# Rescheduling of the attention phase: expert-bias sums moved to another PSUM bank and split in two, filler matmuls removed, engine queues reordered

A Trainium2 kernel in raw Bass, reviewed for correctness before it was run.

## The reference

~~~python
import numpy as np
import jax
import jax.numpy as jnp
def _softmax(x, axis=-1):
    return jax.nn.softmax(x, axis=axis)
def _gelu(x):
    return jax.nn.gelu(x, approximate=True)
def _silu(x):
    return jax.nn.silu(x)
def _sigmoid(x):
    return jax.nn.sigmoid(x)
def _layernorm(x, axis=-1, eps=1e-05):
    m = jnp.mean(x, axis=axis, keepdims=True)
    v = jnp.var(x, axis=axis, keepdims=True)
    return (x - m) / jnp.sqrt(v + eps)
def _scatter_add(tgt, idx, src, axis=0):
    return tgt.at[idx].add(src)
def _segment_sum(src, seg, n):
    return jax.ops.segment_sum(src, seg, n)
kernel_name = 'mk_metaformer_d1_conv_nchw256_r4_eb007f'
def setup_inputs(seed: int=0):
    np.random.seed(seed)
    _w = jnp.asarray
    def _rec_inputs():
        import jax
        import jax.numpy as jnp
        _gk = jax.random.key(seed)
        x = -0.0005207 + 1.001 * jax.random.normal(jax.random.fold_in(_gk, 1), (2, 64, 16, 16), jnp.float32)
        return x
    x = _rec_inputs()
    def _L0_conv_setup():
        import jax, jax.numpy as jnp
        import numpy as np
        NUM_HEADS = 8
        AREA = 4
        EPS = 1e-05
        def _conv1x1(x, w):
            return jnp.einsum('bchw,oc->bohw', x, w)
        def _bn(y, g, b, m, v):
            s = g / jnp.sqrt(v + EPS)
            return y * s[None, :, None, None] + (b - m * s)[None, :, None, None]
        key = jax.random.key(seed)
        ks = jax.random.split(key, 16)
        B, C, H, W = (2, 64, 16, 16)
        d = {}
        d['x'] = jax.random.normal(ks[0], (B, C, H, W), jnp.float32)
        d['w_qk'] = jax.random.normal(ks[1], (2 * C, C), jnp.float32) * 0.06
        d['g_qk'] = jax.random.uniform(ks[2], (2 * C,), jnp.float32, 0.5, 1.5)
        d['b_qk'] = jax.random.normal(ks[3], (2 * C,), jnp.float32) * 0.1
        d['m_qk'] = jax.random.normal(ks[4], (2 * C,), jnp.float32) * 0.1
        d['v_qk'] = jax.random.uniform(ks[5], (2 * C,), jnp.float32, 0.5, 1.5)
        d['w_v'] = jax.random.normal(ks[6], (C, C), jnp.float32) * 0.06
        d['g_v'] = jax.random.uniform(ks[7], (C,), jnp.float32, 0.5, 1.5)
        d['b_v'] = jax.random.normal(ks[8], (C,), jnp.float32) * 0.1
        d['m_v'] = jax.random.normal(ks[9], (C,), jnp.float32) * 0.1
        d['v_v'] = jax.random.uniform(ks[10], (C,), jnp.float32, 0.5, 1.5)
        d['w_p'] = jax.random.normal(ks[11], (C, C), jnp.float32) * 0.06
        d['g_p'] = jax.random.uniform(ks[12], (C,), jnp.float32, 0.5, 1.5)
        d['b_p'] = jax.random.normal(ks[13], (C,), jnp.float32) * 0.1
        d['m_p'] = jax.random.normal(ks[14], (C,), jnp.float32) * 0.1
        d['v_p'] = jax.random.uniform(ks[15], (C,), jnp.float32, 0.5, 1.5)
        return d
    _L0_conv_all = _L0_conv_setup()
    _L0_conv_in = {k: v for k, v in _L0_conv_all.items() if k in ('w_qk', 'g_qk', 'b_qk', 'm_qk', 'v_qk', 'w_v', 'g_v', 'b_v', 'm_v', 'v_v', 'w_p', 'g_p', 'b_p', 'm_p', 'v_p')}
    del _L0_conv_all
    def _L0_ffn_setup():
        import jax, jax.numpy as jnp
        import numpy as np
        TOP_K = 2
        LN_EPS = 1e-05
        key = jax.random.key(seed)
        ks = jax.random.split(key, 8)
        B, S, D, E, H = (16, 256, 64, 8, 256)
        x = jax.random.normal(ks[0], (B, S, D), dtype=jnp.float32)
        Wr = jax.random.normal(ks[1], (D, E), dtype=jnp.float32) * 0.1
        br = jnp.zeros((E,), dtype=jnp.float32)
        ln_g = jnp.ones((E, D), dtype=jnp.float32)
        ln_b = jnp.zeros((E, D), dtype=jnp.float32)
        W1 = jax.random.normal(ks[2], (E, D, H), dtype=jnp.float32) * (1.0 / np.sqrt(D))
        b1 = jnp.zeros((E, H), dtype=jnp.float32)
        W2 = jax.random.normal(ks[3], (E, H, D), dtype=jnp.float32) * (1.0 / np.sqrt(H))
        b2 = jnp.zeros((E, D), dtype=jnp.float32)
        return {'x': x, 'Wr': Wr, 'br': br, 'ln_g': ln_g, 'ln_b': ln_b, 'W1': W1, 'b1': b1, 'W2': W2, 'b2': b2}
    _L0_ffn_all = _L0_ffn_setup()
    _L0_ffn_in = {k: v for k, v in _L0_ffn_all.items() if k in ('Wr', 'br', 'ln_g', 'ln_b', 'W1', 'b1', 'W2', 'b2')}
    del _L0_ffn_all
    return {'x': x, 'L0_conv_w_qk': _L0_conv_in['w_qk'], 'L0_conv_g_qk': _L0_conv_in['g_qk'], 'L0_conv_b_qk': _L0_conv_in['b_qk'], 'L0_conv_m_qk': _L0_conv_in['m_qk'], 'L0_conv_v_qk': _L0_conv_in['v_qk'], 'L0_conv_w_v': _L0_conv_in['w_v'], 'L0_conv_g_v': _L0_conv_in['g_v'], 'L0_conv_b_v': _L0_conv_in['b_v'], 'L0_conv_m_v': _L0_conv_in['m_v'], 'L0_conv_v_v': _L0_conv_in['v_v'], 'L0_conv_w_p': _L0_conv_in['w_p'], 'L0_conv_g_p': _L0_conv_in['g_p'], 'L0_conv_b_p': _L0_conv_in['b_p'], 'L0_conv_m_p': _L0_conv_in['m_p'], 'L0_conv_v_p': _L0_conv_in['v_p'], 'L0_ffn_Wr': _L0_ffn_in['Wr'], 'L0_ffn_br': _L0_ffn_in['br'], 'L0_ffn_ln_g': _L0_ffn_in['ln_g'], 'L0_ffn_ln_b': _L0_ffn_in['ln_b'], 'L0_ffn_W1': _L0_ffn_in['W1'], 'L0_ffn_b1': _L0_ffn_in['b1'], 'L0_ffn_W2': _L0_ffn_in['W2'], 'L0_ffn_b2': _L0_ffn_in['b2']}
def reference(x, L0_conv_w_qk, L0_conv_g_qk, L0_conv_b_qk, L0_conv_m_qk, L0_conv_v_qk, L0_conv_w_v, L0_conv_g_v, L0_conv_b_v, L0_conv_m_v, L0_conv_v_v, L0_conv_w_p, L0_conv_g_p, L0_conv_b_p, L0_conv_m_p, L0_conv_v_p, L0_ffn_Wr, L0_ffn_br, L0_ffn_ln_g, L0_ffn_ln_b, L0_ffn_W1, L0_ffn_b1, L0_ffn_W2, L0_ffn_b2):
    import jax
    import jax.numpy as jnp
    def _L0_conv_ref(x, w_qk, g_qk, b_qk, m_qk, v_qk, w_v, g_v, b_v, m_v, v_v, w_p, g_p, b_p, m_p, v_p):
        import jax, jax.numpy as jnp
        import numpy as np
        NUM_HEADS = 8
        AREA = 4
        EPS = 1e-05
        def _conv1x1(x, w):
            return jnp.einsum('bchw,oc->bohw', x, w)
        def _bn(y, g, b, m, v):
            s = g / jnp.sqrt(v + EPS)
            return y * s[None, :, None, None] + (b - m * s)[None, :, None, None]
        B, C, H, W = x.shape
        N = H * W
        hd = C // NUM_HEADS
        qk = _bn(_conv1x1(x, w_qk), g_qk, b_qk, m_qk, v_qk)
        qk = qk.reshape(B, 2 * C, N).transpose(0, 2, 1)
        vv = _bn(_conv1x1(x, w_v), g_v, b_v, m_v, v_v)
        vv = vv.reshape(B, C, N).transpose(0, 2, 1)
        Ba, Na = (B * AREA, N // AREA)
        qk = qk.reshape(Ba, Na, 2 * C)
        vv = vv.reshape(Ba, Na, C)
        q, k = (qk[..., :C], qk[..., C:])
        q = q.reshape(Ba, Na, NUM_HEADS, hd).transpose(0, 2, 3, 1)
        k = k.reshape(Ba, Na, NUM_HEADS, hd).transpose(0, 2, 3, 1)
        v = vv.reshape(Ba, Na, NUM_HEADS, hd).transpose(0, 2, 3, 1)
        scale = hd ** (-0.5)
        attn = jnp.einsum('bhdi,bhdj->bhij', q, k) * scale
        attn = jax.nn.softmax(attn, axis=-1)
        out = jnp.einsum('bhdj,bhij->bihd', v, attn)
        out = out.reshape(B, N, C).reshape(B, H, W, C).transpose(0, 3, 1, 2)
        return _bn(_conv1x1(out, w_p), g_p, b_p, m_p, v_p)
    def _L0_ffn_ref(x, Wr, br, ln_g, ln_b, W1, b1, W2, b2):
        import jax, jax.numpy as jnp
        import numpy as np
        TOP_K = 2
        LN_EPS = 1e-05
        B, S, D = x.shape
        N = B * S
        xt = x.reshape(N, D)
        logits = xt @ Wr + br
        probs = jax.nn.softmax(logits, axis=-1)
        top_p, top_idx = jax.lax.top_k(probs, TOP_K)
        weights = top_p / top_p.sum(axis=-1, keepdims=True)
        mu = xt.mean(axis=-1, keepdims=True)
        var = ((xt - mu) ** 2).mean(axis=-1, keepdims=True)
        xn = (xt - mu) * jax.lax.rsqrt(var + LN_EPS)
        xe = xn[None, :, :] * ln_g[:, None, :] + ln_b[:, None, :]
        h = jax.nn.gelu(jnp.einsum('end,edh->enh', xe, W1) + b1[:, None, :], approximate=False)
        y = jnp.einsum('enh,ehd->end', h, W2) + b2[:, None, :]
        y_tok = jnp.transpose(y, (1, 0, 2))
        sel = jnp.take_along_axis(y_tok, top_idx[:, :, None], axis=1)
        out = (weights[:, :, None] * sel).sum(axis=1)
        return out.reshape(B, S, D)
    def _gn(v, G=32, eps=1e-05):
        B_, C_, H_, W_ = v.shape
        g = v.reshape(B_, G, C_ // G, H_, W_)
        m = jnp.mean(g, axis=(2, 3, 4), keepdims=True)
        s = jnp.var(g, axis=(2, 3, 4), keepdims=True)
        return ((g - m) / jnp.sqrt(s + eps)).reshape(v.shape)
    def _ln_c(v, eps=1e-06):
        m = jnp.mean(v, axis=1, keepdims=True)
        s = jnp.var(v, axis=1, keepdims=True)
        return (v - m) / jnp.sqrt(s + eps)
    def _ln_t(v, eps=1e-05):
        m = jnp.mean(v, axis=-1, keepdims=True)
        s = jnp.var(v, axis=-1, keepdims=True)
        return (v - m) / jnp.sqrt(s + eps)
    def _to_tokens(v):
        B_, C_, H_, W_ = v.shape
        return v.reshape(B_, C_, H_ * W_).transpose(0, 2, 1)
    def _from_tokens(t, like):
        B_, C_, H_, W_ = like.shape
        return t.transpose(0, 2, 1).reshape(B_, C_, H_, W_)
    x = x + _L0_conv_ref(_ln_c(x), L0_conv_w_qk, L0_conv_g_qk, L0_conv_b_qk, L0_conv_m_qk, L0_conv_v_qk, L0_conv_w_v, L0_conv_g_v, L0_conv_b_v, L0_conv_m_v, L0_conv_v_v, L0_conv_w_p, L0_conv_g_p, L0_conv_b_p, L0_conv_m_p, L0_conv_v_p)
    t = _to_tokens(x)
    t = t + _L0_ffn_ref(_ln_t(t), L0_ffn_Wr, L0_ffn_br, L0_ffn_ln_g, L0_ffn_ln_b, L0_ffn_W1, L0_ffn_b1, L0_ffn_W2, L0_ffn_b2)
    x = _from_tokens(t, x)
    return x
_drawn_inputs = setup_inputs
def setup_inputs(seed=0):
    import zlib
    import numpy as np
    out = dict(_drawn_inputs(seed))
    spreads = {'L0_ffn_br': (0.0, 0.1),
     'L0_ffn_ln_g': (1.0, 0.2),
     'L0_ffn_ln_b': (0.0, 0.1),
     'L0_ffn_b1': (0.0, 0.1),
     'L0_ffn_b2': (0.0, 0.1)}
    factors = {'L0_conv_b_qk': 7.008,
     'L0_conv_m_qk': 15.698,
     'L0_conv_v_qk': 18.074,
     'L0_conv_g_qk': 6.104}
    for name, (base, spread) in spreads.items():
        noise = np.random.default_rng([zlib.crc32(name.encode()), seed]).standard_normal(out[name].shape)
        drawn = base * np.exp(spread * noise) if base else spread * noise
        out[name] = jnp.asarray(drawn.astype(out[name].dtype))
    for name, factor in factors.items():
        out[name] = (out[name] * factor).astype(out[name].dtype)
    return out
~~~

## The kernel before

This version passed the check below.

~~~python
from contextlib import ExitStack
import numpy as np
import concourse.bass as bass
from concourse import mybir
F32 = mybir.dt.float32
F32R = mybir.dt.float32r
BF16 = mybir.dt.bfloat16
U32 = mybir.dt.uint32
ALU = mybir.AluOpType
ACT = mybir.ActivationFunctionType
AX = mybir.AxisListType
P = 128
B, C, N = 2, 64, 256
HEADS, HD = 8, 8
AREAS = 4
T = N // AREAS
HALVES = 2
NH = N // HALVES
AH = AREAS // HALVES
HP = HEADS // 2
E, HID = 8, 256
CH = E * HID // P
CE = HID // P
EP = E // 2
EPS_BN, EPS_C, EPS_T = 1e-5, 1e-6, 1e-5
CENTER = N
MEAN_B = CENTER + P
IDENT = 0
MEAN_D = IDENT + P
HMASK = MEAN_D + 1
IOTA = HMASK + HEADS
NEGHALF = IOTA + E
QSCALE = NEGHALF + 4
FOLD = QSCALE + 8
NCONST = FOLD + C
GAMMA, BETA, MEAN, VAR = 0, 4, 8, 12
LNG = 16
LNB = LNG + E
B2 = LNB + E
B1 = B2 + EP
BR = B1 + CH
WR = BR + E
NPAR = WR + E
H_RING, G_RING = 3, 6
LAG = 2
NORM2_AT = 5
FILL = [8, 2, 8, 0, 0, 0]
WARM = 6
def metaformer(nc, x_split, x_double, consts, params, wqkv, wproj, w1, w2, out):
    ctx = ExitStack()
    with ctx:
        def sb(name, shape, dt=F32):
            return ctx.enter_context(nc.sbuf_tensor(name, shape, dt))
        def sem(name):
            return ctx.enter_context(nc.semaphore(name))
        xs = sb("xs", [P, N + P + B])
        xd = sb("xd", [P, B, N])
        cst = sb("cst", [P, NCONST])
        par = sb("par", [P, NPAR])
        wq = sb("wq", [P, 3, P])
        wp = sb("wp", [P, B, P])
        w1s = sb("w1s", [P, E * HID])
        w2s = sb("w2s", [P, CH, C])
        warm = sb("warm", [P, 512], BF16)
        xc = sb("xc", [P, N])
        sq = sb("sq", [P, N])
        vare = sb("vare", [P, HALVES, B])
        rstd = sb("rstd", [P, HALVES, B])
        rstdw = sb("rstdw", [P, HALVES, B, C])
        xn = sb("xn", [P, N])
        kaff = sb("kaff", [P, N])
        kmask = sb("kmask", [P, AREAS, HEADS, T])
        qblk = sb("qblk", [P, AREAS, B, T])
        vblk = sb("vblk", [P, AREAS * HP, 32])
        bnv = sb("bnv", [P, 4])
        bnr = sb("bnr", [P, 4])
        bnst0 = sb("bnst0", [P, 8])
        bnms = sb("bnms", [P, 4])
        bnst = sb("bnst", [P, 8])
        ptot = sb("ptot", [P, 1])
        xt = sb("xt", [P, B, N])
        rowmax = sb("rowmax", [P, 2, HEADS])
        sdif = sb("sdif", [P, 2, HEADS, T])
        prob = sb("prob", [P, 2, HEADS * T])
        rsum = sb("rsum", [P, AREAS, HEADS])
        rz = sb("rz", [P, AREAS, HEADS])
        rzw = sb("rzw", [P, AREAS, HEADS, P // HEADS])
        probT = sb("probT", [P, 2, HP, P])
        rzs = sb("rzs", [P, HALVES, AH * P])
        on = sb("on", [P, HALVES, AH, B, T])
        x1 = sb("x1", [P, HALVES, B, NH])
        xc2 = sb("xc2", [P, HALVES, B, NH])
        sq2 = sb("sq2", [P, HALVES, B, NH])
        var2 = sb("var2", [P, HALVES, 2, B])
        rstd2 = sb("rstd2", [P, HALVES, 2, B])
        rstdw2 = sb("rstdw2", [P, HALVES, B, P])
        xn2 = sb("xn2", [P, HALVES, B * NH])
        xr = sb("xr", [P, HALVES, B * NH], F32R)
        lgs = sb("lgs", [P, HALVES, B, E])
        lg = sb("lg", [P, HALVES, B, E])
        top = sb("top", [P, HALVES, B, 8])
        topi = sb("topi", [P, HALVES, B, 8], U32)
        dif = sb("dif", [P, HALVES, B])
        th = sb("th", [P, HALVES, B])
        g12 = sb("g12", [P, HALVES, 2, B])
        eq = sb("eq", [P, HALVES, 2, B, E])
        gate = sb("gate", [P, B, E, C])
        gateT = sb("gateT", [P, HALVES, EP, B * NH])
        w1hi = sb("w1hi", [P, E * HID], F32R)
        w1lo = sb("w1lo", [P, E * HID], F32R)
        w1g = sb("w1g", [P, 2, HID])
        cb = sb("cb", [P, CH])
        hg = sb("hg", [P, G_RING, B * NH])
        yg = sb("yg", [P, 2, B * NH])
        acc = sb("acc", [P, HALVES, B * NH])
        res = sb("res", [C, HALVES, B, NH])
        tiny = sb("tiny", [P, 1])
        bank = [ctx.enter_context(nc.psum_tensor(f"bank{i}", [P, 512], F32)) for i in range(8)]
        XC = [bank[7], bank[6]]
        VARB = [bank[5], bank[4]]
        RB = [bank[3], bank[2]]
        QP = [bank[0], bank[4]]
        KP = [bank[1], bank[5]]
        VP = [bank[7], bank[6]]
        S = [bank[0], bank[1]]
        BIAS = bank[2][:, 256:256 + CH]
        PT = [bank[2], bank[3]]
        OT = [bank[4], bank[5]]
        RZ = bank[6]
        MISC = bank[7]
        ROUT = [bank[4], bank[5]]
        GATE = [bank[4], bank[5]]
        H = [bank[0], bank[1], bank[2]]
        Y = [bank[3], bank[6]]
        FIN = [bank[4], bank[5]]
        ident = cst[:, IDENT:IDENT + P]
        (l_xs, l_cst, l_par, l_wq, l_wp, l_xd, l_w1a, l_w1b, l_w2) = (
            sem("l_" + n) for n in ("xs", "cst", "par", "wq", "wp", "xd", "w1a", "w1b", "w2"))
        stored = sem("stored")
        (p_xc, p_var, p_rb, p_q, p_k, p_v, p_pt, p_s, p_t, p_o, p_rz, p_cb, p_proj, p_xc2, p_var2,
         p_rb2, p_lg, p_gate, p_h, p_y, p_fin) = (sem("p_" + n) for n in (
            "xc", "var", "rb", "q", "k", "v", "ptot", "s", "t", "o", "rz", "cb", "proj", "xc2",
            "var2", "rb2", "lg", "gate", "h", "y", "fin"))
        (a_sq, a_q, a_v, a_p, a_pt, a_rzs, a_sq2, a_th, a_g) = (sem("a_" + n) for n in (
            "sq", "q", "v", "prob", "probT", "rzs", "sq2", "tanh", "gelu"))
        (v_xc, v_vare, v_xn, v_bn, v_kaff, v_kmask, v_ptot, v_xt, v_max, v_sub, v_sum, v_rz, v_on,
         v_x1, v_xc2, v_var2, v_xn2, v_hi, v_lo, v_lg, v_top, v_g12, v_eq, v_gate, v_gateT,
         v_cb, v_yg, v_acc, v_res, v_rstdw, v_rzw, v_rstdw2) = (sem("v_" + n) for n in (
            "xc", "vare", "xn", "bn", "kaff", "kmask", "ptot", "xt", "max", "sub", "sum", "rz",
            "on", "x1", "xc2", "var2", "xn2", "hi", "lo", "lg", "top", "g12", "eq", "gate",
            "gateT", "cb", "yg", "acc", "res", "rstdw", "rzw", "rstdw2"))
        (g_warm, g_zero, g_rstd, g_bnr, g_kmask, g_w1hi, g_w1g, g_w1lo, g_rstd2) = (
            sem("g_" + n) for n in (
                "warm", "zero", "rstd", "bnr", "kmask", "w1hi", "w1g", "w1lo", "rstd2"))
        block = ctx.enter_context(nc.Block())
        @block.sync
        def _(sp):
            sp.dma_start(xs[:, :], x_split).then_inc(l_xs, 16)
            sp.dma_start(par[:, :], params).then_inc(l_par, 16)
            sp.dma_start(cst[:, :], consts).then_inc(l_cst, 16)
            sp.dma_start(w1s[0:C, :], w1).then_inc(l_w1a, 16)
            sp.dma_start(wq[:, :, :], wqkv).then_inc(l_wq, 16)
            sp.dma_start(w1s[C:P, :], w1).then_inc(l_w1b, 16)
            sp.dma_start(wp[:, :, :], wproj).then_inc(l_wp, 16)
            sp.dma_start(xd[:, :, :], x_double).then_inc(l_xd, 16)
            sp.dma_start(w2s[:, :, :], w2).then_inc(l_w2, 16)
            for f in range(HALVES):
                sp.wait_ge(v_res, f + 1)
                sp.dma_start(out[f], res[:, f]).then_inc(stored, 16)
            sp.wait_ge(stored, 16 * HALVES)
        @block.gpsimd
        def _(pool):
            pool.memset(warm[:, :], 0.0).then_inc(g_warm, 1)
            pool.memset(qblk[:, :, :, :], 0.0).then_inc(g_zero, 1)
            pool.memset(vblk[:, :, :], 0.0).then_inc(g_zero, 1)
            pool.wait_ge(l_cst, 16)
            pool.wait_ge(v_bn, 1)
            pool.tensor_tensor(bnr[:, :], bnv[:, :], cst[:, NEGHALF:NEGHALF + 4], ALU.pow)\
                .then_inc(g_bnr, 1)
            for f in range(HALVES):
                pool.wait_ge(v_vare, f + 1)
                pool.tensor_tensor(rstd[:, f], vare[:, f], cst[:, NEGHALF:NEGHALF + B], ALU.pow)\
                    .then_inc(g_rstd, 1)
            pool.wait_ge(l_par, 16)
            pool.wait_ge(l_w1a, 16)
            pool.wait_ge(l_w1b, 16)
            def w1_hi(e):
                cols = slice(e * HID, (e + 1) * HID)
                pool.tensor_scalar(w1hi[:, cols], w1s[:, cols], par[:, LNG + e:LNG + e + 1], 1.0,
                                   ALU.mult, ALU.mult).then_inc(g_w1hi, 1)
            def w1_g(e):
                if e >= 2:
                    pool.wait_ge(g_w1lo, e - 1)
                cols = slice(e * HID, (e + 1) * HID)
                pool.tensor_scalar(w1g[:, e % 2], w1s[:, cols], par[:, LNG + e:LNG + e + 1], 1.0,
                                   ALU.mult, ALU.mult).then_inc(g_w1g, 1)
            def w1_lo(e):
                cols = slice(e * HID, (e + 1) * HID)
                pool.wait_ge(g_w1g, e + 1)
                pool.wait_ge(g_w1hi, e + 1)
                pool.tensor_tensor(w1lo[:, cols], w1g[:, e % 2], w1hi[:, cols].bitcast(F32),
                                   ALU.subtract).then_inc(g_w1lo, 1)
            def norm2(f):
                for i in range(2):
                    pool.wait_ge(v_var2, 2 * f + i + 1)
                    pool.tensor_tensor(rstd2[:, f, i], var2[:, f, i],
                                       cst[:, NEGHALF:NEGHALF + B], ALU.pow).then_inc(g_rstd2, 1)
            for a in range(1, AREAS, 2):
                pool.wait_ge(v_kaff, a // AH + 1)
                pool.tensor_tensor(
                    kmask[:, a], kaff[:, None, a * T:(a + 1) * T].broadcast_to((P, HEADS, T)),
                    cst[:, HMASK:HMASK + HEADS, None].broadcast_to((P, HEADS, T)), ALU.mult)\
                    .then_inc(g_kmask, 1)
            for e in range(E):
                w1_hi(e)
                w1_g(e)
                w1_lo(e)
                if e == NORM2_AT:
                    norm2(0)
            norm2(1)
        @block.scalar
        def _(act):
            act.wait_ge(g_warm, 1)
            act.activation(tiny[:, :], warm[:, 0:1], ACT.Exp)
            act.wait_ge(p_xc, 1)
            act.activation(sq[:, 0:NH], XC[0][:, 0:NH], ACT.Square).then_inc(a_sq, 1)
            act.wait_ge(v_xc, 1)
            act.activation(sq[:, NH:N], XC[1][:, 0:NH], ACT.Square).then_inc(a_sq, 1)
            act.wait_ge(v_bn, 5)
            act.wait_ge(g_zero, 2)
            for f in range(HALVES):
                act.wait_ge(p_q, f + 1)
                for b in range(B):
                    rows = slice(b * C, (b + 1) * C)
                    act.activation(qblk[rows, AH * f:AH * (f + 1), b, :],
                                   QP[f][rows, 0:NH].rearrange("p (a i) -> p a i", a=AH),
                                   ACT.Identity, bias=bnst[rows, 4:5], scale=bnst[rows, 0:1])\
                        .then_inc(a_q, 1)
                act.wait_ge(p_v, f + 1)
                for i in range(AH):
                    for h in range(2):
                        rows, cols = slice(h * T, (h + 1) * T), slice(16 * h, 16 * h + 16)
                        a = AH * f + i
                        act.activation(vblk[rows, HP * a:HP * (a + 1), cols],
                                       VP[f][i * T:(i + 1) * T, 0:P].rearrange("p (a c) -> p a c", c=32)[:, :, cols],
                                       ACT.Copy).then_inc(a_v, 1)
            def exp(a):
                act.wait_ge(v_sub, a + 1)
                if a >= 2:
                    act.wait_ge(p_t, a - 1)
                    act.wait_ge(v_sum, a - 1)
                act.activation(prob[:, a % 2, :], sdif[:, a % 2].rearrange("p h j -> p (h j)"),
                               ACT.Exp).then_inc(a_p, 1)
            def turned(a):
                act.wait_ge(p_t, a + 1)
                if a >= 2:
                    act.wait_ge(p_o, a - 1)
                act.activation(probT[:, a % 2].rearrange("p h i -> p (h i)"), PT[a % 2][:, :],
                               ACT.Copy).then_inc(a_pt, 1)
            def inverse_sums(f):
                act.wait_ge(p_rz, f + 1)
                act.activation(rzs[:, f, :], RZ[:, f * AH * P:(f + 1) * AH * P], ACT.Copy,
                               scale=bnst[:, 2:3]).then_inc(a_rzs, 1)
            def squares2(f):
                act.wait_ge(p_xc2, f + 1)
                act.activation(sq2[:, f].rearrange("p b n -> p (b n)"), MISC[:, 0:B * NH],
                               ACT.Square).then_inc(a_sq2, 1)
            def tanh(f):
                act.wait_ge(v_top, 5 * f + 5)
                act.activation(th[:, f, :], dif[:, f, :], ACT.Tanh, scale=0.5).then_inc(a_th, 1)
            def gelu(f, c):
                n = f * CH + c
                if n == 0:
                    act.wait_ge(v_cb, 1)
                act.wait_ge(p_h, n + 1)
                if n >= G_RING:
                    act.wait_ge(p_y, n - G_RING + 1)
                act.activation(hg[:, n % G_RING, :], H[n % H_RING][:, 0:B * NH], ACT.Gelu,
                               bias=cb[:, c:c + 1]).then_inc(a_g, 1)
            exp(0)
            exp(1)
            turned(0)
            turned(1)
            exp(2)
            inverse_sums(0)
            exp(3)
            turned(2)
            squares2(0)
            turned(3)
            inverse_sums(1)
            act.activation(tiny[:, :], warm[:, 0:1], ACT.Gelu)
            pieces = {(0, 4): lambda: tanh(0), (0, 5): lambda: squares2(1), (0, 13): lambda: tanh(1)}
            for f in range(HALVES):
                for c in range(CH):
                    if (f, c) in pieces:
                        pieces[f, c]()
                    gelu(f, c)
        @block.vector
        def _(dve):
            dve.wait_ge(l_par, 16)
            dve.tensor_scalar(bnv[:, :], par[:, VAR:VAR + 4], EPS_BN, None, ALU.add).then_inc(v_bn, 1)
            dve.wait_ge(p_xc, 2)
            dve.tensor_copy(xc[:, NH:N], XC[1][:, 0:NH]).then_inc(v_xc, 1)
            dve.wait_ge(a_sq, 1)
            dve.tensor_copy(xc[:, 0:NH], XC[0][:, 0:NH]).then_inc(v_xc, 1)
            dve.wait_ge(g_bnr, 1)
            dve.tensor_tensor(bnst0[:, 0:4], par[:, GAMMA:GAMMA + 4], bnr[:, :], ALU.mult)\
                .then_inc(v_bn, 1)
            for f in range(HALVES):
                dve.wait_ge(p_var, f + 1)
                dve.tensor_scalar(vare[:, f, :], VARB[f][:, 0:B], EPS_C, None, ALU.add)\
                    .then_inc(v_vare, 1)
            dve.wait_ge(v_bn, 2)
            dve.tensor_tensor(bnms[:, :], par[:, MEAN:MEAN + 4], bnst0[:, 0:4], ALU.mult)\
                .then_inc(v_bn, 1)
            dve.wait_ge(v_bn, 3)
            dve.tensor_tensor(bnst0[:, 4:8], par[:, BETA:BETA + 4], bnms[:, :], ALU.subtract)\
                .then_inc(v_bn, 1)
            dve.wait_ge(v_bn, 4)
            dve.wait_ge(l_cst, 16)
            dve.tensor_tensor(bnst[:, :], bnst0[:, :], cst[:, QSCALE:QSCALE + 8], ALU.mult)\
                .then_inc(v_bn, 1)
            dve.wait_ge(v_xc, 2)
            for f in range(HALVES):
                dve.wait_ge(g_rstd, f + 1)
                dve.tensor_copy(rstdw[:, f], rstd[:, f, :, None].broadcast_to((P, B, C))).then_inc(v_rstdw, 1)
            for f in range(HALVES):
                dve.wait_ge(p_rb, f + 1)
                dve.tensor_tensor(xn[:, f * NH:(f + 1) * NH], xc[:, f * NH:(f + 1) * NH],
                                  RB[f][:, 0:NH], ALU.mult).then_inc(v_xn, 1)
            dve.wait_ge(v_bn, 5)
            def k_affine(f):
                dve.wait_ge(p_k, f + 1)
                dve.tensor_scalar(kaff[:, f * NH:(f + 1) * NH], KP[f][:, 0:NH], bnst[:, 1:2],
                                  bnst[:, 5:6], ALU.mult, ALU.add).then_inc(v_kaff, 1)
            def k_masked(a):
                dve.wait_ge(v_kaff, a // AH + 1)
                dve.tensor_tensor(
                    kmask[:, a], kaff[:, None, a * T:(a + 1) * T].broadcast_to((P, HEADS, T)),
                    cst[:, HMASK:HMASK + HEADS, None].broadcast_to((P, HEADS, T)), ALU.mult)\
                    .then_inc(v_kmask, 1)
            def score_max(a):
                dve.wait_ge(p_s, a + 1)
                dve.tensor_reduce(rowmax[:, a % 2, :], S[a % 2][:, :].rearrange("p (h j) -> p h j", h=HEADS),
                                  AX.X, ALU.max).then_inc(v_max, 1)
            def score_sub(a):
                dve.wait_ge(v_max, a + 1)
                if a >= 2:
                    dve.wait_ge(a_p, a - 1)
                dve.tensor_tensor(sdif[:, a % 2], S[a % 2][:, :].rearrange("p (h j) -> p h j", h=HEADS),
                                  rowmax[:, a % 2, :, None].broadcast_to((P, HEADS, T)),
                                  ALU.subtract).then_inc(v_sub, 1)
            def prob_sum(a):
                dve.wait_ge(a_p, a + 1)
                dve.tensor_reduce(rsum[:, a, :], prob[:, a % 2, :].rearrange("p (h j) -> p h j", h=HEADS),
                                  AX.X, ALU.add).then_inc(v_sum, 1)
            def prob_inverse(f):
                areas = slice(AH * f, AH * (f + 1))
                dve.wait_ge(v_sum, AH * (f + 1))
                dve.reciprocal(rz[:, areas, :], rsum[:, areas, :]).then_inc(v_rz, 1)
                dve.wait_ge(v_rz, f + 1)
                dve.tensor_copy(rzw[:, areas].rearrange("p a h r -> p (a h) r"),
                                rz[:, areas, :].rearrange("p a h -> p (a h)")[:, :, None]
                                .broadcast_to((P, AH * HEADS, P // HEADS))).then_inc(v_rzw, 1)
            def normalise(f):
                dve.wait_ge(p_o, AH * (f + 1))
                dve.wait_ge(a_rzs, f + 1)
                dve.tensor_tensor(on[:, f].rearrange("p a b i -> p (a b i)"), OT[f][:, 0:AH * P],
                                  rzs[:, f, :], ALU.mult).then_inc(v_on, 1)
            def residual(f):
                dve.wait_ge(p_proj, f + 1)
                dve.wait_ge(v_xt, 1)
                dve.scalar_tensor_tensor(out=x1[:, f], in0=MISC[:, 0:B * NH].rearrange("p (b n) -> p b n", b=B),
                                         scalar=bnst[:, 3:4], in1=xt[:, :, f * NH:(f + 1) * NH],
                                         op0=ALU.mult, op1=ALU.add).then_inc(v_x1, 1)
            def centred2(f):
                dve.wait_ge(a_sq2, f + 1)
                dve.tensor_copy(xc2[:, f].rearrange("p b n -> p (b n)"), MISC[:, 0:B * NH])\
                    .then_inc(v_xc2, 1)
            def variance2(f):
                dve.wait_ge(p_var2, f + 1)
                dve.tensor_scalar(var2[:, f, 0, :], ROUT[f][:, 0:B], 1.0 + EPS_T, EPS_T * EPS_T,
                                  ALU.mult, ALU.add).then_inc(v_var2, 1)
                dve.tensor_scalar(var2[:, f, 1, :], ROUT[f][:, 0:B], EPS_T, None, ALU.add)\
                    .then_inc(v_var2, 1)
            def spread2(f):
                dve.wait_ge(g_rstd2, 2 * f + 1)
                dve.tensor_copy(rstdw2[:, f], rstd2[:, f, 0, :, None].broadcast_to((P, B, P)))\
                    .then_inc(v_rstdw2, 1)
            def normed2(f):
                dve.wait_ge(p_rb2, f + 1)
                dve.wait_ge(v_xc2, f + 1)
                dve.tensor_tensor(xn2[:, f, :], xc2[:, f].rearrange("p b n -> p (b n)"),
                                  MISC[:, 0:B * NH], ALU.mult).then_inc(v_xn2, 1)
                dve.wait_ge(v_xn2, f + 1)
                dve.tensor_copy(xr[:, f, :], xn2[:, f, :]).then_inc(v_hi, 1)
                dve.wait_ge(v_hi, f + 1)
                dve.tensor_tensor(xr[C:P, f, :], xn2[C:P, f, :], xr[C:P, f, :].bitcast(F32),
                                  ALU.subtract).then_inc(v_lo, 1)
            def router(f):
                dve.wait_ge(p_lg, f + 1)
                dve.wait_ge(g_rstd2, 2 * f + 2)
                dve.tensor_tensor(lgs[:, f], ROUT[f][:, 64:64 + B * E].rearrange("p (b e) -> p b e", b=B),
                                  rstd2[:, f, 1, :, None].broadcast_to((P, B, E)), ALU.mult)\
                    .then_inc(v_lg, 1)
                dve.wait_ge(v_lg, 2 * f + 1)
                dve.tensor_tensor(lg[:, f], lgs[:, f], par[:, None, BR:BR + E].broadcast_to((P, B, E)),
                                  ALU.add).then_inc(v_lg, 1)
                dve.wait_ge(v_lg, 2 * f + 2)
                for b in range(B):
                    dve.max(top[:, f, b, :], lg[:, f, b, :]).then_inc(v_top, 1)
                dve.wait_ge(v_top, 5 * f + 2)
                for b in range(B):
                    dve.max_index(topi[:, f, b, :], top[:, f, b, :], lg[:, f, b, :]).then_inc(v_top, 1)
                dve.tensor_tensor(dif[:, f, :], top[:, f, :, 0], top[:, f, :, 1], ALU.subtract)\
                    .then_inc(v_top, 1)
                dve.wait_ge(v_top, 5 * f + 5)
                for i in range(2):
                    dve.tensor_tensor(eq[:, f, i], cst[:, None, IOTA:IOTA + E].broadcast_to((P, B, E)),
                                      topi[:, f, :, i:i + 1].broadcast_to((P, B, E)), ALU.is_equal)\
                        .then_inc(v_eq, 1)
            def gates(f):
                dve.wait_ge(a_th, f + 1)
                dve.tensor_scalar(g12[:, f, 0, :], th[:, f, :], 0.5, 0.5, ALU.mult, ALU.add)\
                    .then_inc(v_g12, 1)
                dve.tensor_scalar(g12[:, f, 1, :], th[:, f, :], -0.5, 0.5, ALU.mult, ALU.add)\
                    .then_inc(v_g12, 1)
                dve.wait_ge(v_g12, 2 * f + 2)
                for i in range(2):
                    dve.wait_ge(v_eq, 4 * f + 2)
                    dve.tensor_tensor(eq[:, f, i], eq[:, f, i],
                                      g12[:, f, i, :, None].broadcast_to((P, B, E)), ALU.mult)\
                        .then_inc(v_eq, 1)
                dve.wait_ge(v_eq, 4 * f + 4)
                if f == 1:
                    dve.wait_ge(p_gate, 2)
                dve.tensor_tensor(gate[:, :, :, :], eq[:, f, 0, :, :, None].broadcast_to((P, B, E, C)),
                                  eq[:, f, 1, :, :, None].broadcast_to((P, B, E, C)), ALU.add)\
                    .then_inc(v_gate, 1)
            def gates_turned(f, i):
                dve.wait_ge(p_gate, 2 * f + i + 1)
                dve.tensor_copy(gateT[:, f, 2 * i:2 * i + 2, :].rearrange("p e n -> p (e n)"),
                                GATE[f][:, :]).then_inc(v_gateT, 1)
            def mix(f, p):
                n = f * EP + p
                dve.wait_ge(p_y, f * CH + 2 * CE * (p + 1))
                dve.wait_ge(v_gateT, 2 * f + p // 2 + 1)
                dst = acc[:, f, :] if p == 0 else yg[:, p % 2, :]
                dve.scalar_tensor_tensor(out=dst, in0=Y[n % 2][:, 0:B * NH], scalar=par[:, B2 + p:B2 + p + 1],
                                         in1=gateT[:, f, p, :], op0=ALU.add, op1=ALU.mult)\
                    .then_inc(v_yg, 1)
                dve.wait_ge(v_yg, n + 1)
                if p > 0:
                    if p > 1:
                        dve.wait_ge(v_acc, f * (EP - 1) + p - 1)
                    dve.tensor_tensor(acc[:, f, :], acc[:, f, :], yg[:, p % 2, :], ALU.add)\
                        .then_inc(v_acc, 1)
            def result(f):
                dve.wait_ge(p_fin, f + 1)
                dve.tensor_tensor(res[:, f].rearrange("p b n -> p (b n)"), FIN[f][0:C, 0:B * NH],
                                  x1[0:C, f].rearrange("p b n -> p (b n)"), ALU.add).then_inc(v_res, 1)
            k_affine(0)
            k_masked(0)
            k_affine(1)
            k_masked(2)
            score_max(0)
            score_max(1)
            score_sub(0)
            score_sub(1)
            dve.wait_ge(p_cb, 1)
            dve.tensor_tensor(cb[:, :], BIAS, par[:, B1:B1 + CH], ALU.add).then_inc(v_cb, 1)
            dve.wait_ge(p_pt, 1)
            dve.tensor_scalar(ptot[:, :], MISC[:, 384:385], bnst[:, 3:4], bnst[:, 7:8], ALU.mult, ALU.add)\
                .then_inc(v_ptot, 1)
            prob_sum(0)
            dve.wait_ge(l_xd, 16)
            dve.wait_ge(v_ptot, 1)
            dve.tensor_scalar(xt[:, :, :].rearrange("p b n -> p (b n)"), xd[:, :, :].rearrange("p b n -> p (b n)"),
                              ptot[:, 0:1], None, ALU.add).then_inc(v_xt, 1)
            prob_sum(1)
            prob_inverse(0)
            score_max(2)
            score_sub(2)
            normalise(0)
            score_max(3)
            residual(0)
            score_sub(3)
            prob_sum(2)
            centred2(0)
            variance2(0)
            prob_sum(3)
            prob_inverse(1)
            spread2(0)
            normed2(0)
            normalise(1)
            router(0)
            residual(1)
            gates(0)
            gates_turned(0, 0)
            centred2(1)
            variance2(1)
            gates_turned(0, 1)
            mix(0, 0)
            spread2(1)
            normed2(1)
            mix(0, 1)
            router(1)
            mix(0, 2)
            gates(1)
            mix(0, 3)
            gates_turned(1, 0)
            gates_turned(1, 1)
            result(0)
            for p in range(EP):
                mix(1, p)
            result(1)
        @block.tensor
        def _(pe):
            def keep_warm(n, scratch):
                for _ in range(n):
                    pe.matmul(scratch[:, :], warm[:, 0:P], warm[:, :], start=True, stop=True)
            def expert_bias(c0, c1):
                if c0 == 0:
                    pe.wait_ge(l_w1a, 16)
                    pe.wait_ge(l_par, 16)
                for c in range(c0, c1):
                    e = c // CE
                    mm = pe.matmul(BIAS[:, c:c + 1], w1s[0:C, c * P:(c + 1) * P],
                                   par[0:C, LNB + e:LNB + e + 1], start=True, stop=True)
                if c1 == CH:
                    mm.then_inc(p_cb, 1)
            pe.wait_ge(g_warm, 1)
            keep_warm(WARM, bank[0])
            pe.wait_ge(l_xs, 16)
            for f in range(HALVES):
                pe.matmul(XC[f][:, 0:NH], xs[:, CENTER:CENTER + P], xs[:, f * NH:(f + 1) * NH],
                          start=True, stop=True).then_inc(p_xc, 1)
            for f in range(HALVES):
                pe.wait_ge(a_sq, f + 1)
                pe.matmul(VARB[f][:, 0:B], sq[:, f * NH:(f + 1) * NH], xs[:, MEAN_B:MEAN_B + B],
                          start=True, stop=True).then_inc(p_var, 1)
            keep_warm(FILL[0], bank[0])
            pe.wait_ge(l_cst, 16)
            for f in range(HALVES):
                pe.wait_ge(v_rstdw, f + 1)
                pe.transpose(RB[f][:, 0:NH], rstdw[:, f].rearrange("p b c -> p (b c)"), ident)\
                    .then_inc(p_rb, 1)
            keep_warm(FILL[1], bank[0])
            pe.wait_ge(l_wq, 16)
            for f in range(HALVES):
                pe.wait_ge(v_xn, f + 1)
                x_f = xn[:, f * NH:(f + 1) * NH]
                if f == 1:
                    pe.wait_ge(v_vare, 2)
                pe.matmul(KP[f][:, 0:NH], wq[:, 1, :], x_f, start=True, stop=True).then_inc(p_k, 1)
                pe.matmul(QP[f][:, 0:NH], wq[:, 0, :], x_f, start=True, stop=True).then_inc(p_q, 1)
                if f == 0:
                    pe.wait_ge(v_xc, 2)
                    pe.wait_ge(a_sq, 2)
                mm = pe.matmul(VP[f][:, 0:P], x_f, wq[:, 2, :], start=True, stop=True)
                mm.then_inc(p_v, 1)
            def scores(a):
                if a < 2:
                    pe.wait_ge(a_q, 2 * B if a == 1 and AH == 1 else B)
                    pe.wait_ge(v_kaff, 1)
                if a >= 2:
                    pe.wait_ge(a_q, 2 * B)
                    pe.wait_ge(v_sub, a - 1)
                pe.wait_ge(g_kmask if a % 2 else v_kmask, a // 2 + 1)
                pe.matmul(S[a % 2][:, :], qblk[:, a].rearrange("p b i -> p (b i)"),
                          kmask[:, a].rearrange("p h j -> p (h j)"), start=True, stop=True)\
                    .then_inc(p_s, 1)
            def turn(a):
                pe.wait_ge(a_p, a + 1)
                if a < 2:
                    pe.wait_ge(v_xn, 2)
                    pe.wait_ge(v_cb, 1)
                else:
                    pe.wait_ge(a_pt, a - 1)
                for h in range(HP):
                    mm = pe.transpose(PT[a % 2][:, h * P:(h + 1) * P], prob[:, a % 2, h * P:(h + 1) * P], ident)
                mm.then_inc(p_t, 1)
            def attend(a):
                f, i = a // AH, a % AH
                pe.wait_ge(a_pt, a + 1)
                pe.wait_ge(a_v, 2 * AH * (f + 1))
                if a == 0:
                    pe.wait_ge(a_q, 2 * B)
                    pe.wait_ge(v_kaff, 2)
                for h in range(HP):
                    mm = pe.matmul(OT[f][32 * h:32 * h + 32, i * P:(i + 1) * P], vblk[:, a * HP + h, :],
                                   probT[:, a % 2, h, :], start=True, stop=True)
                mm.then_inc(p_o, 1)
            def inverse_rows(f):
                pe.wait_ge(v_rzw, f + 1)
                if f == 0:
                    pe.wait_ge(a_v, 2 * AH * HALVES)
                else:
                    pe.wait_ge(a_rzs, 1)
                for a in range(AH * f, AH * (f + 1)):
                    mm = pe.transpose(RZ[:, a * P:(a + 1) * P], rzw[:, a].rearrange("p h r -> p (h r)"), ident)
                mm.then_inc(p_rz, 1)
            def shift_of_v():
                pe.wait_ge(l_wp, 16)
                pe.wait_ge(v_bn, 5)
                pe.wait_ge(a_v, 2 * AH)
                pe.matmul(MISC[:, 384:385], wp[:, 0, :], bnst[:, 6:7], start=True, stop=True)\
                    .then_inc(p_pt, 1)
            def project(f):
                pe.wait_ge(v_on, f + 1)
                if f == 0:
                    pe.wait_ge(v_ptot, 1)
                else:
                    pe.wait_ge(v_xn2, 1)
                for b in range(B):
                    mm = pe.matmul(MISC[:, b * NH:(b + 1) * NH], wp[:, b, :], on[:, f, :, b, :],
                                   start=True, stop=True)
                mm.then_inc(p_proj, 1)
            def centre2(f):
                pe.wait_ge(v_x1, f + 1)
                pe.matmul(MISC[:, 0:B * NH], xs[:, CENTER:CENTER + P],
                          x1[:, f].rearrange("p b n -> p (b n)"), start=True, stop=True).then_inc(p_xc2, 1)
            def var2_rows(f):
                pe.wait_ge(a_sq2, f + 1)
                for b in range(B):
                    mm = pe.matmul(ROUT[f][:, b:b + 1], sq2[:, f, b, :], cst[:, MEAN_D:MEAN_D + 1],
                                   start=True, stop=True)
                mm.then_inc(p_var2, 1)
            def spread2(f):
                pe.wait_ge(v_rstdw2, f + 1)
                pe.wait_ge(v_xc2, f + 1)
                for b in range(B):
                    mm = pe.transpose(MISC[:, b * NH:(b + 1) * NH], rstdw2[:, f, b, :], ident)
                mm.then_inc(p_rb2, 1)
            def logits(f):
                pe.wait_ge(v_xc2, f + 1)
                pe.wait_ge(v_var2, 2 * f + 2)
                for b in range(B):
                    mm = pe.matmul(ROUT[f][:, 64 + b * E:64 + (b + 1) * E], xc2[:, f, b, :],
                                   par[:, WR:WR + E], start=True, stop=True)
                mm.then_inc(p_lg, 1)
            def gate_rows(f, i):
                if i == 0:
                    pe.wait_ge(v_gate, f + 1)
                else:
                    pe.wait_ge(v_gateT, 2 * f + 1)
                for p in range(2 * i, 2 * i + 2):
                    for b in range(B):
                        mm = pe.transpose(GATE[f][:, ((p % 2) * B + b) * NH:((p % 2) * B + b + 1) * NH],
                                          gate[:, b, 2 * p:2 * p + 2, :].rearrange("p e c -> p (e c)"), ident)
                mm.then_inc(p_gate, 1)
            def hidden(f, c):
                n = f * CH + c
                e = c // CE
                if f == 0 and c % CE == 0:
                    pe.wait_ge(g_w1hi, e + 1)
                    pe.wait_ge(g_w1lo, e + 1)
                if c == 0:
                    pe.wait_ge(v_lo, f + 1)
                if n >= H_RING:
                    pe.wait_ge(a_g, n - H_RING + 1)
                pe.matmul(H[n % H_RING][:, 0:B * NH], w1hi[:, c * P:(c + 1) * P], xr[:, f, :],
                          start=True, stop=False)
                pe.matmul(H[n % H_RING][:, 0:B * NH], w1lo[:, c * P:(c + 1) * P], xr[:, f, :],
                          start=False, stop=True).then_inc(p_h, 1)
            def expert_out(f, c):
                n = f * CH + c
                e, half = c // CE, c % CE
                pair = f * EP + e // 2
                if n == 0:
                    pe.wait_ge(l_w2, 16)
                if c % (2 * CE) == 0 and pair >= 2:
                    pe.wait_ge(v_yg, pair - 1)
                if n == 2 * CE:
                    pe.wait_ge(a_rzs, 2)
                pe.wait_ge(a_g, n + 1)
                rows = slice(C * (e % 2), C * (e % 2) + C)
                pe.matmul(Y[pair % 2][rows, 0:B * NH], w2s[:, c, :], hg[:, n % G_RING, :],
                          start=(half == 0), stop=(half == CE - 1)).then_inc(p_y, 1)
            def sum_rows(f):
                pe.wait_ge(v_acc, (EP - 1) * (f + 1))
                pe.wait_ge(v_gateT, 2 * f + 2)
                pe.matmul(FIN[f][0:C, 0:B * NH], cst[:, FOLD:FOLD + C], acc[:, f, :], start=True, stop=True)\
                    .then_inc(p_fin, 1)
            scores(0)
            scores(1)
            shift_of_v()
            expert_bias(0, CH)
            keep_warm(FILL[2], bank[3])
            turn(0)
            scores(2)
            turn(1)
            scores(3)
            keep_warm(FILL[3], bank[5])
            attend(0)
            attend(1)
            inverse_rows(0)
            keep_warm(FILL[4], bank[5])
            project(0)
            turn(2)
            centre2(0)
            turn(3)
            var2_rows(0)
            attend(2)
            attend(3)
            inverse_rows(1)
            logits(0)
            keep_warm(FILL[5], bank[0])
            spread2(0)
            between = {
                (0, 2): [lambda: project(1)],
                (0, 4): [lambda: centre2(1)],
                (0, 6): [lambda: var2_rows(1), lambda: gate_rows(0, 0)],
                (0, 7): [lambda: logits(1), lambda: gate_rows(0, 1)],
                (0, 9): [lambda: spread2(1)],
                (1, 1): [lambda: gate_rows(1, 0)],
                (1, 3): [lambda: gate_rows(1, 1)],
                (1, 4): [lambda: sum_rows(0)],
            }
            steps = [(f, c) for f in range(HALVES) for c in range(CH)]
            for n, (f, c) in enumerate(steps):
                hidden(f, c)
                if n >= LAG:
                    expert_out(*steps[n - LAG])
                for piece in between.get((f, c), []):
                    piece()
            for step in steps[-LAG:]:
                expert_out(*step)
            sum_rows(1)
def shape_constants():
    row = np.arange(P)
    same = row[:, None] // C == row[None, :] // C
    first = np.zeros((P, P + B), np.float32)
    first[:, 0:P] = np.eye(P) - same / C
    first[:, P:P + B] = (row[:, None] // C == np.arange(B)) / C
    c = np.zeros((P, NCONST), np.float32)
    c[:, IDENT:IDENT + P] = np.eye(P)
    c[:, MEAN_D] = 1.0 / P
    c[:, HMASK:HMASK + HEADS] = (row[:, None] % C) // HD == np.arange(HEADS)
    c[:, IOTA:IOTA + E] = np.arange(E)
    c[:, NEGHALF:NEGHALF + 4] = -0.5
    c[:, QSCALE:QSCALE + 8] = 1.0
    c[:, [QSCALE, QSCALE + 4]] = HD ** -0.5
    c[:, FOLD:FOLD + C] = row[:, None] % C == np.arange(C)
    return first, c
def kernel(**inputs):
    import concourse.bacc as bacc
    from concourse.bass_utils import run_bass_kernel_spmd
    a = {k.replace("L0_", ""): np.asarray(v) for k, v in inputs.items()}
    x = a["x"].reshape(B, C, N)
    split = lambda v: np.tile(v, 2)
    head = lambda v: np.repeat(v.reshape(HEADS, 1, HD), B, 1).reshape(P)
    par = np.zeros((P, NPAR), np.float32)
    for col, kind in ((GAMMA, "g"), (BETA, "b"), (MEAN, "m"), (VAR, "v")):
        qk = a[f"conv_{kind}_qk"]
        par[:, col] = split(qk[:C])
        par[:, col + 1] = split(qk[C:])
        par[:, col + 2] = head(a[f"conv_{kind}_v"])
        par[:, col + 3] = split(a[f"conv_{kind}_p"])
    par[:, LNG:LNG + E] = np.tile(a["ffn_ln_g"].T, (2, 1))
    par[:C, LNB:LNB + E] = a["ffn_ln_b"].T
    par[:, B2:B2 + EP] = a["ffn_b2"].reshape(EP, P).T
    par[:, B1:B1 + CH] = a["ffn_b1"].reshape(CH, P).T
    par[:, BR:BR + E] = a["ffn_br"]
    par[:C, WR:WR + E] = a["ffn_Wr"]
    wqkv = np.zeros((B, C, 3, P), np.float32)
    wproj = np.zeros((HEADS, B, HD, B, 2, C), np.float32)
    wv = np.zeros((B, C, HEADS, B, HD), np.float32)
    for b in range(B):
        wqkv[b, :, 0, b * C:(b + 1) * C] = a["conv_w_qk"][:C].T
        wqkv[b, :, 1, b * C:(b + 1) * C] = a["conv_w_qk"][C:].T
        wv[b, :, :, b, :] = a["conv_w_v"].T.reshape(C, HEADS, HD)
        for copy in range(2):
            wproj[:, b, :, b, copy, :] = a["conv_w_p"].T.reshape(HEADS, HD, C)
    wqkv[:, :, 2, :] = wv.reshape(B, C, P)
    first, rest = shape_constants()
    arrays = {
        "x_split": np.concatenate([x.reshape(P, N), first], 1),
        "x_double": np.tile(x.transpose(1, 0, 2), (2, 1, 1)),
        "consts": rest,
        "params": par,
        "wqkv": wqkv.reshape(P, 3, P),
        "wproj": wproj.reshape(P, B, P),
        "w1": a["ffn_W1"].transpose(1, 0, 2).reshape(C, E * HID),
        "w2": a["ffn_W2"].reshape(CH, P, C).transpose(1, 0, 2),
    }
    arrays = {k: np.ascontiguousarray(v) for k, v in arrays.items()}
    nc = bacc.Bacc("TRN2", target_bir_lowering=False, num_devices=1)
    aps = [nc.dram_tensor(k, v.shape, F32, kind="ExternalInput").ap() for k, v in arrays.items()]
    out = nc.dram_tensor("out", (HALVES, C, B, NH), F32, kind="ExternalOutput").ap()
    metaformer(nc, *aps, out)
    r = run_bass_kernel_spmd(nc, [arrays], core_ids=[0])
    got = np.asarray(r.results[0]["out"])
    return np.ascontiguousarray(got.transpose(2, 1, 0, 3)).reshape(a["x"].shape)
~~~

## The change

The change shortens the attention phase by filling idle gaps with useful work in place of dummy matmuls. The expert-bias columns move from bank 2 to spare columns of bank 7. Six of them are computed while the first normalisation is still pending, and with the columns out of bank 2 `turn(0)` no longer has to wait for `cb`. The TensorE, ScalarE and VectorE queues are reordered so that half 0 reaches its residual, centring and variance sooner, and the Pool handles the second normalisation after expert 3 instead of expert 5.

~~~diff
--- before.py
+++ after.py
@@ -42,10 +42,11 @@
 WR = BR + E
 NPAR = WR + E
 H_RING, G_RING = 3, 6
 LAG = 2
-NORM2_AT = 5
-FILL = [8, 2, 8, 0, 0, 0]
+NORM2_AT = 3
+BIAS_EARLY = 6
+FILL = [0, 0, 0, 0, 0, 0]
 WARM = 6
 def metaformer(nc, x_split, x_double, consts, params, wqkv, wproj, w1, w2, out):
     ctx = ExitStack()
     with ctx:
@@ -122,9 +123,9 @@
         QP = [bank[0], bank[4]]
         KP = [bank[1], bank[5]]
         VP = [bank[7], bank[6]]
         S = [bank[0], bank[1]]
-        BIAS = bank[2][:, 256:256 + CH]
+        BIAS = bank[7][:, 400:400 + CH]
         PT = [bank[2], bank[3]]
         OT = [bank[4], bank[5]]
         RZ = bank[6]
         MISC = bank[7]
@@ -280,13 +281,13 @@
             exp(0)
             exp(1)
             turned(0)
             turned(1)
+            inverse_sums(0)
             exp(2)
-            inverse_sums(0)
+            squares2(0)
             exp(3)
             turned(2)
-            squares2(0)
             turned(3)
             inverse_sums(1)
             act.activation(tiny[:, :], warm[:, 0:1], ACT.Gelu)
             pieces = {(0, 4): lambda: tanh(0), (0, 5): lambda: squares2(1), (0, 13): lambda: tanh(1)}
@@ -472,20 +473,20 @@
             dve.wait_ge(p_pt, 1)
             dve.tensor_scalar(ptot[:, :], MISC[:, 384:385], bnst[:, 3:4], bnst[:, 7:8], ALU.mult, ALU.add)\
                 .then_inc(v_ptot, 1)
             prob_sum(0)
+            prob_sum(1)
+            prob_inverse(0)
             dve.wait_ge(l_xd, 16)
             dve.wait_ge(v_ptot, 1)
             dve.tensor_scalar(xt[:, :, :].rearrange("p b n -> p (b n)"), xd[:, :, :].rearrange("p b n -> p (b n)"),
                               ptot[:, 0:1], None, ALU.add).then_inc(v_xt, 1)
-            prob_sum(1)
-            prob_inverse(0)
             score_max(2)
+            score_max(3)
             score_sub(2)
             normalise(0)
-            score_max(3)
+            score_sub(3)
             residual(0)
-            score_sub(3)
             prob_sum(2)
             centred2(0)
             variance2(0)
             prob_sum(3)
@@ -522,8 +523,12 @@
             def expert_bias(c0, c1):
                 if c0 == 0:
                     pe.wait_ge(l_w1a, 16)
                     pe.wait_ge(l_par, 16)
+                    pe.wait_ge(v_xc, 2)
+                    pe.wait_ge(a_sq, 2)
+                elif c0 == BIAS_EARLY:
+                    pe.wait_ge(a_v, 2 * AH)
                 for c in range(c0, c1):
                     e = c // CE
                     mm = pe.matmul(BIAS[:, c:c + 1], w1s[0:C, c * P:(c + 1) * P],
                                    par[0:C, LNB + e:LNB + e + 1], start=True, stop=True)
@@ -538,8 +543,9 @@
             for f in range(HALVES):
                 pe.wait_ge(a_sq, f + 1)
                 pe.matmul(VARB[f][:, 0:B], sq[:, f * NH:(f + 1) * NH], xs[:, MEAN_B:MEAN_B + B],
                           start=True, stop=True).then_inc(p_var, 1)
+            expert_bias(0, BIAS_EARLY)
             keep_warm(FILL[0], bank[0])
             pe.wait_ge(l_cst, 16)
             for f in range(HALVES):
                 pe.wait_ge(v_rstdw, f + 1)
@@ -573,9 +579,8 @@
             def turn(a):
                 pe.wait_ge(a_p, a + 1)
                 if a < 2:
                     pe.wait_ge(v_xn, 2)
-                    pe.wait_ge(v_cb, 1)
                 else:
                     pe.wait_ge(a_pt, a - 1)
                 for h in range(HP):
                     mm = pe.transpose(PT[a % 2][:, h * P:(h + 1) * P], prob[:, a % 2, h * P:(h + 1) * P], ident)
@@ -609,8 +614,9 @@
             def project(f):
                 pe.wait_ge(v_on, f + 1)
                 if f == 0:
                     pe.wait_ge(v_ptot, 1)
+                    pe.wait_ge(v_cb, 1)
                 else:
                     pe.wait_ge(v_xn2, 1)
                 for b in range(B):
                     mm = pe.matmul(MISC[:, b * NH:(b + 1) * NH], wp[:, b, :], on[:, f, :, b, :],
@@ -683,31 +689,31 @@
                 pe.matmul(FIN[f][0:C, 0:B * NH], cst[:, FOLD:FOLD + C], acc[:, f, :], start=True, stop=True)\
                     .then_inc(p_fin, 1)
             scores(0)
             scores(1)
+            expert_bias(BIAS_EARLY, CH)
             shift_of_v()
-            expert_bias(0, CH)
             keep_warm(FILL[2], bank[3])
+            scores(2)
             turn(0)
-            scores(2)
             turn(1)
             scores(3)
-            keep_warm(FILL[3], bank[5])
             attend(0)
             attend(1)
             inverse_rows(0)
+            keep_warm(FILL[3], bank[5])
+            project(0)
             keep_warm(FILL[4], bank[5])
-            project(0)
+            centre2(0)
             turn(2)
-            centre2(0)
+            var2_rows(0)
             turn(3)
-            var2_rows(0)
             attend(2)
+            logits(0)
             attend(3)
-            inverse_rows(1)
-            logits(0)
             keep_warm(FILL[5], bank[0])
             spread2(0)
+            inverse_rows(1)
             between = {
                 (0, 2): [lambda: project(1)],
                 (0, 4): [lambda: centre2(1)],
                 (0, 6): [lambda: var2_rows(1), lambda: gate_rows(0, 0)],
~~~

## The check

The check is the build for the chip, then a run in the instruction-level simulator with its race detector on. The run must end, and the outputs must be finite and agree with the reference within bounds. The ways it can end:

A. it passes
B. a data race: two accesses to the same memory (SBUF, PSUM or DRAM) that nothing orders, a PSUM bank conflict among them
C. a semaphore race: a wait that different increments can meet, or an increment or clear that is not ordered with a wait and can change what the wait sees
D. deadlock or hang: instructions wait on each other for ever, whether the build finds the cycle, the simulator stops, or the run times out
E. NaN or inf turns up in an output or on the way
F. wrong values: finite, but they differ from the reference by more than the check allows
G. a read of memory that was never written or still holds another tile's data, or an access out of bounds
H. the build refuses the kernel: no space, an operand or instruction that the hardware rules do not allow, or a check of the builder such as low-precision accumulation
I. the chip stops the program with an error

## The review, before the run

**Bank 7 is the main risk, because it gains a tenant.** `BIAS = bank[7][:, 400:400 + CH]` now shares a bank with `XC[0]`, `VP[0]` and `MISC`. Its accesses in order:
- `XC[0]` is read by ScalarE (`a_sq` 1) and VectorE (`v_xc` 2). `expert_bias(0, 6)` waits for `v_xc` 2 and `a_sq` 2. Safe.
- `VP[0]` is written by the same PE queue. Its `start=True` clears written-bits in the bank, not data, so columns 400–405 survive. The old code relied on the same thing, with 16 `start=True` columns in one bank.
- ScalarE reads `VP[0]` four times (`a_v` reaches 4). `expert_bias(6, 16)` waits `a_v >= 2 * AH = 4`. Safe.
- `expert_bias(6, 16)` increments `p_cb`, and the next PE instruction group is `shift_of_v()`. It writes `MISC[:, 384:385]`, also bank 7, on all 128 partitions.
- VectorE waits only `p_cb >= 1`, then reads `BIAS` into `cb`. It waits for `p_pt` only after that.

**The doubtful pair is therefore the `cb` read against the `shift_of_v` write.** `shift_of_v` waits on `l_wp`, `v_bn` 5 and `a_v` 4. None of these follows the `cb` read, and the `cb` read does not follow `p_pt`. Columns 384 and 400–415 are disjoint, but bank and quadrants are the same. The Trainium skill's PSUM page says a TensorE write and a VectorE read in one bank and quadrant collide even at different addresses.

The old order was `shift_of_v(); expert_bias(0, CH)` with `BIAS` in bank 2, so the pair could not meet. The change both swaps the calls and merges the banks. The new `pe.wait_ge(v_cb, 1)` sits in `project(0)`, one bank-7 write too late.

By time, VectorE probably reads well after the write, since four 512-element operations precede it. That is luck of timing, not an order. The rest of the kernel orders even disjoint columns of one bank: `logits` waits `v_var2`, `inverse_rows(1)` waits `a_rzs`, `project(0)` waits `v_ptot`. It also orders reads against reads (`dve.wait_ge(a_sq, 1)` before copying `XC[0]`). This pair is the only exception found.

**Other banks, checked safe.**
- Bank 2: `turn(0)` drops `v_cb`, but `BIAS` has left; `v_xn` 2 covers `RB[1]`.
- Banks 0 and 1: `scores(2)` and `scores(3)` wait `v_sub` 1 and 2.
- Bank 4: `logits(0)` still waits `v_var2` 2. The neighbouring `attend(2)` and `attend(3)` use bank 5.
- Bank 6: the later `inverse_rows(1)` keeps its `a_rzs` 1 wait. `expert_out` at n = 4 waits `a_rzs` 2.

**SBUF reuse, checked safe.**
- `rowmax`: `score_max(3)` follows `p_s` 4, and `scores(3)` follows `v_sub` 2.
- `sdif`: `score_sub(2)` and `score_sub(3)` wait `a_p` 1 and 2.
- `prob`: `exp(2)` and `exp(3)` wait `p_t` and `v_sum` 1 and 2.
- `probT`: `turned(2)` and `turned(3)` wait `p_o` 1 and 2.

**Deadlock, traced.**
- Beyond `a_q` 4 and the `kmask` counts, `scores(2)` and `scores(3)` need only `v_sub` 1 and 2.
- `inverse_sums(0)` needs `p_rz` 1, which follows `prob_inverse(0)`.
- `normalise(0)` → `project(0)` → `residual(0)` → `centre2(0)` → `squares2(0)` completes without `exp(3)`.
- `exp(3)` needs `v_sub` 4, which precedes `residual(0)`.
- `turn(3)` → `attend(2)` → `logits(0)` → `attend(3)` → `spread2(0)` needs `norm2(0)`. The Pool reaches that after expert 3 without needing later PE work. No cycle.

**Counts and values.** `p_cb` gets one increment, because only the call with `c1 == CH` makes it. All 16 bias columns are written before the read. `w1s` and `par` are covered by `l_w1a` and `l_par`. Arithmetic is unchanged, and `keep_warm(0, …)` emits nothing.

**Least trust:** `expert_bias(BIAS_EARLY, CH)` followed directly by `shift_of_v()`.

A 0.24, B 0.70, C 0.01, D 0.02, E 0.005, F 0.01, G 0.005, H 0.005, I 0.005

Forecast: B

## The result

The version failed with a data race.

~~~text
PsumBankConflict: PSUM bank conflict (core 0): DVE READ(bank7) and the earlier PE WRITE(bank7) both use PSUM bank 7, partitions 0-31, and nothing orders them: the earlier instruction is PE instruction #37 and engine DVE is only synchronized with PE instructions through #36. Two engines may not access one 2048-byte PSUM bank within the same 32-partition quadrant at the same time, reads included and whether or not their bytes overlap (here partitions 0-127 on PE and 0-127 on DVE): the bank is one single-ported RAM per partition and the hardware does not arbitrate. On trn2 the NEFF runs to completion and NRT reports TRAINIUM_NC_ERROR_TYPE_PSUM_COLLISION (NRT_EXEC_COMPLETED_WITH_ERR, code 1004), a colliding read can return corrupted data and a colliding Activation or DVE write is mostly dropped; measured for every pairing of a PE write, an Activation read or write and a DVE read or write in one block, clean across quadrants and across banks. Order the two with a semaphore wait, or put them on different banks. (neuron-cc's scheduler fences such pairs, in a pass concourse does not run; Tile serializes the accesses to each PSUM bank.)
Prior Instruction I-581 :  PE Matmult wait:S[a_v]>=4 out=[dt.float32@bank7_set+384:[[512, 128], [1, 1]]] in=[dt.float32@bnst_set+6:[[8, 128], [1, 1]], dt.float32@wp_set:[[256, 128], [1, 128]]] start_tensor_calc=True stop_tensor_calc=True tile_size=(128, 128) tile_position=(0, 0)  update:S[p_ptot]++1
Current Instruction I-339 : DVE TensorTensor wait:S[p_cb]>=1 out=[dt.float32@cb_set:[[16, 128], [1, 16]]] in=[dt.float32@bank7_set+400:[[512, 128], [1, 16]], dt.float32@par_set+36:[[68, 128], [1, 16]]] op=AluOpType.add  update:S[v_cb]++1
~~~

## The repair

A later version passed the same check. Against the failing version:

~~~diff
--- before.py
+++ after.py
@@ -468,9 +468,9 @@
             score_max(1)
             score_sub(0)
             score_sub(1)
+            dve.wait_ge(p_pt, 1)
             dve.wait_ge(p_cb, 1)
             dve.tensor_tensor(cb[:, :], BIAS, par[:, B1:B1 + CH], ALU.add).then_inc(v_cb, 1)
-            dve.wait_ge(p_pt, 1)
             dve.tensor_scalar(ptot[:, :], MISC[:, 384:385], bnst[:, 3:4], bnst[:, 7:8], ALU.mult, ALU.add)\
                 .then_inc(v_ptot, 1)
             prob_sum(0)
~~~

## Why

The fault is a pair of bank 7 accesses that no semaphore orders. On the PE side, the new order is:

`expert_bias(BIAS_EARLY, CH)`
`shift_of_v()`

The last bias matmul increments `p_cb`. The next PE instruction writes `MISC[:, 384:385]` and increments `p_pt`. On the VectorE side the code is:

`dve.wait_ge(p_cb, 1)`
`dve.tensor_tensor(cb[:, :], BIAS, par[:, B1:B1 + CH], ALU.add).then_inc(v_cb, 1)`
`dve.wait_ge(p_pt, 1)`

Because `BIAS = bank[7][:, 400:400 + CH]` and `MISC = bank[7]`, the read of columns 400–415 and the write of column 384 fall in one bank, on all 128 partitions.

The instruction numbers in the message can be counted out in the PE code:
- `WARM` gives 6 matmuls, the centring 2 (8) and the variance 2 (10).
- `expert_bias(0, BIAS_EARLY)` gives 6 (16). `FILL` is all zeros.
- The two `RB` transposes make 18 and the six k, q and v matmuls make 24.
- `scores(0)` and `scores(1)` make 26.
- `expert_bias(BIAS_EARLY, CH)` gives 10, ending at 36.
- `shift_of_v()` is 37.

So meeting `p_cb` synchronises VectorE through #36, and the conflicting write is #37. The printed instructions agree: the PE matmul writes `bank7_set+384` and updates `p_ptot`, and the DVE add reads `bank7_set+400` after waiting on `p_cb`.

In the reverse direction nothing holds #37 back either. `shift_of_v` waits for `l_wp`, `v_bn` 5 and `a_v` 4, all independent of the `cb` read. The added `pe.wait_ge(v_cb, 1)` guards `project(0)`, which comes later.

Two edits combine here. With `BIAS` in bank 2, the pair used different banks. With `shift_of_v()` ahead of the final bias matmuls, as in the earlier version, `p_cb` would also have implied that the column 384 write was done, since matmuls finish in program order. No run of either edit alone is shown.

The repair moves one line: `dve.wait_ge(p_pt, 1)` now precedes the `cb` read. `p_pt` is incremented by #37 itself, so the read starts only after that write has completed. This is a real order between the two accesses, so it cures the fault rather than silencing the check. No hazard is left behind the read, because the next bank 7 write, in `project(0)`, waits for `v_cb` 1 and `v_ptot` 1.

The move cannot deadlock, since `shift_of_v` waits on nothing that follows in the VectorE queue at that point. `ptot` already needed `p_pt`, so the wait is not a new one; it only stands earlier in the queue, where it can delay `cb` and the work queued behind it. The retained `dve.wait_ge(p_cb, 1)` is implied by PE order and harmless. The diff contains nothing else, and that version passed the check.

The evidence does not settle whether the two accesses would overlap in time, nor what the later wait costs.

## On a chip

It could do harm on a chip: the Trainium skill's PSUM page reports that a TensorE write and a VectorE read overlapping in one bank and quadrant raise a collision error, even at disjoint columns, and that the read mostly returns wrong data. The missing order is in the code, but nothing shown says whether these two instructions would actually overlap on a given run.

## The review in hindsight

The review named the right pair and the right letter. The deciding step was to list every access to bank 7 in queue order after `BIAS` moved there, and then to ask which semaphore covers the write that follows `p_cb`. It checked both directions: `shift_of_v` waits on nothing after the `cb` read, and "the `cb` read does not follow `p_pt`". It also saw that disjoint columns do not help, and that the new `v_cb` wait in `project(0)` comes one write too late.

Its statement that VectorE "probably reads well after the write" was an estimate that nothing shown measures, but the review rested no conclusion on it. Its statement that this pair was the only exception found agrees with the repair, which orders only this pair and passes.

## What to carry to other kernels

When a PSUM result moves to a bank that already has users, list every access to that bank by every engine and order each cross-engine pair that shares a quadrant, whatever columns they touch. A semaphore from one producer covers nothing that this engine does after the instruction that carries the increment; a later write by the same engine to the same bank needs an order of its own against the reader, in one direction or the other. When calls are also reordered, recheck which earlier writes a wait used to imply.
